# A change to a kernel

A Trainium2 kernel in raw Bass. Each change is traced through the code before it is run; then its result is given, and at the end why.

## The inputs

The reference program's inputs, by name, type and shape:

~~~text
x: float32 [128, 64, 128]
ctx_1024: float32 [128, 64, 128]
L0_attn_Wq: float32 [128, 128]
L0_attn_bq: float32 [128]
L0_attn_Wk: float32 [128, 128]
L0_attn_bk: float32 [128]
L0_attn_Wv: float32 [128, 128]
L0_attn_bv: float32 [128]
L0_ffn_gate_W: float32 [8, 128]
L0_ffn_w1_e: float32 [8, 128, 512]
L0_ffn_w3_e: float32 [8, 128, 512]
L0_ffn_w2_e: float32 [8, 512, 128]
L0_ffn_w1_s: float32 [8, 128, 64]
L0_ffn_w3_s: float32 [8, 128, 64]
L0_ffn_w2_s: float32 [8, 64, 128]
~~~

## The kernel

This version passes the check below. Parts that the changes do not touch are left out, as marked.

~~~python
from contextlib import ExitStack
import concourse.bass as bass
from concourse import mybir
F32 = mybir.dt.float32
BF16 = mybir.dt.bfloat16
I32 = mybir.dt.int32
U32 = mybir.dt.uint32
ACT = mybir.ActivationFunctionType
ALU = mybir.AluOpType
AX = mybir.AxisListType
ds = bass.ds
P = 128
B, S, D = 128, 64, 128
T = B * S
GT = 4
GN = GT * P
NG = T // GN
NT = T // P
GB = GN // S
E, F, K = 8, 512, 2
FC = F // P
NS, FS = 8, 64
SHARED = E
NB = T * K // P + E
EPS = 1e-5
Q_SCALE = float(D) ** -0.5
X_SCALE = 1.0 / S
ALPHA = 0.5
assert NS * FS == F and NB % 2 == 0 and NG % 2 == 0 and NT <= 256 and 2 * P <= 256 and NB <= 256
class Done:
    def __init__(self, engine, sem, before=0):
        self.engine, self.sem, self.before, self.n = engine, sem, before, 0
    def add(self, instruction):
        self.n += 1
        return instruction.then_inc(self.sem, 1)
    def wait(self):
        self.engine.wait_ge(self.sem, self.before + self.n)
    def link(self, instruction):
        self.add(instruction)
        self.wait()
class Turns:
    def __init__(self, engine, sem, name, first):
        self.engine, self.sem, self.count = engine, sem, engine.alloc_register(name)
        engine.reg_mov(self.count, first)
    def wait(self, value):
        if isinstance(value, int):
            self.engine.wait_ge(self.sem, value)
        else:
            self.engine.wait_ge(self.sem, self.engine.snap(self.count))
            self.engine.reg_add(self.count, self.count, 1)
def over(ap, n):
    return ap.unsqueeze(2).broadcast_to([ap.shape[0], ap.shape[1], n])
def across(ap, n):
    return ap.unsqueeze(1).broadcast_to([ap.shape[0], n, ap.shape[1]])
def decoder(nc, x, ctx, wq, bq, wk, bk, wv, bv, gate_w, w1_e, w3_e, w2_e, w1_s, w3_s, w2_s, out):
    stack = ExitStack()
    with stack:
        def sb(name, shape, dt=F32):
            return stack.enter_context(nc.sbuf_tensor(name, shape, dt))
        def sem(name):
            return stack.enter_context(nc.semaphore(name))
        bank = [stack.enter_context(nc.psum_tensor(f"bank{i}", [P, 512], F32)) for i in range(8)]
# ... lines 63 to 65 left out
        x2_rows = nc.dram_tensor("x2_rows", (T, D), F32, kind="Internal").ap()
        x2T_cols = nc.dram_tensor("x2T_cols", (D, T), F32, kind="Internal").ap()
        y_rows = nc.dram_tensor("y_rows", (T * K + NB * P, D), F32, kind="Internal").ap()
        def group_rows(rows, g):
            return rows[ds(g * GN, GN), :].rearrange("(j p) d -> p j d", p=P)
# ... lines 71 to 87 left out
def attention(nc, sem, bank, m):
# ... lines 89 to 95 left out
    with stack:
        def sb(name, shape, dt=F32):
            return stack.enter_context(nc.sbuf_tensor(name, shape, dt))
        def pair(name, shape, dt=F32):
            return [sb(f"{name}{n}", shape, dt) for n in range(2)]
        def sems(names):
            return [sem(n) for n in names.split()]
# ... lines 103 to 113 left out
        c_in = pair("c_in", [P, GT, D])
        xT = sb("xT", [P, GN])
        cT = sb("cT", [P, GN])
        x1T = sb("x1T", [P, GN])
        x2T = pair("x2T", [P, GN])
        eq = sb("eq", [P, GT, D])
        ek = pair("ek", [P, GB, S])
        ev = sb("ev", [P, GB, S])
        qT = pair("qT", [P, GN])
        vn = sb("vn", [P, GB, S])
        v = pair("v", [P, GT, D])
        sc_a = sb("sc_a", [P, GT, P])
# ... lines 126 to 129 left out
        x2 = pair("x2_", [P, GT, D])
        nmax = sb("nmax", [P, GT])
        kvmax = sb("kvmax", [P, 2, GB])
        kvneg = sb("kvneg", [P, 2, GB])
        kvbias = sb("kvbias", [P, 2, GB])
        sums = sb("sums", [P, GT + 2 * GB])
        rsum = pair("rsum", [P, GT + 2 * GB])
        st = pair("st", [P, GT, 6])
        mv = pair("mv", [P, GT, 2])
# ... lines 139 to 143 left out
        x_ld, r_ld, c_ld, stored = (sems(f"{n}0 {n}1") for n in ("x_ld", "r_ld", "c_ld", "stored"))
        xT_ps, xT_ok, q_ps, k_ps, v_ps, qmax_ok, kvmax_ok, kvneg_ok, kvbias_ok = sems(
            "xT_ps xT_ok q_ps k_ps v_ps qmax_ok kvmax_ok kvneg_ok kvbias_ok")
        eq_ok, ek_ok, ev_ok, rqk_ok, rv_ok, vn_ok, qT_ps, qT_ok, vT_ps, v_ok = sems(
            "eq_ok ek_ok ev_ok rqk_ok rv_ok vn_ok qT_ps qT_ok vT_ps v_ok")
        sa_ps, sa_ok, o1_ps, cT_ps, cT_ok, x1T_ps, x1T_ok, sx_ps, sx_ok, o2_ps = sems(
            "sa_ps sa_ok o1_ps cT_ps cT_ok x1T_ps x1T_ok sx_ps sx_ok o2_ps")
        y_ok, st_ok, mv_ok, ve_ok, rs_ok, xn_ok = (
            sems(f"{n}1 {n}2") for n in ("y_ok", "st_ok", "mv_ok", "ve_ok", "rs_ok", "xn_ok"))
        x2T_ps, x2T_ok, l_ps, vs_ok, ix_ok, top_ok = sems("x2T_ps x2T_ok l_ps vs_ok ix_ok top_ok")
        def tiles(b):
            return bank[b][:, :].rearrange("p (j n) -> p j n", j=GT)
        def batches(b):
            return bank[b][:, :].rearrange("p (j n) -> p j n", j=GB)
        def later(g, n):
            return not isinstance(g, int) or g >= n
        def steps(engine, step, first, stages):
            def at_of(j, par, known):
                def at(s):
                    if known is not None and not 0 <= known - s < NG:
                        return None
                    return (j * 2 + par - s, j + (par - s) // 2, (par - s) % 2)
                return at
            for i in range(first):
                step(at_of(i // 2, i % 2, i))
            with engine.Fori(first // 2, NG // 2) as j:
                for par in range(2):
                    step(at_of(j, par, None))
            for i in range(NG, NG + stages - 1):
                step(at_of(i // 2, i % 2, i))
        FIRST, STAGES = 6, 5
        PROJECT, SOFTEN, MIX, CROSS, ROUTE = range(STAGES)
        block = stack.enter_context(nc.Block())
        @block.sync
        def _(sp):
            for n, w in enumerate((m["wq"], m["wk"], m["wv"])):
                sp.dma_start(w_raw[:, n, :], w).then_inc(small_in, 16)
            sp.dma_start(gw_raw[:, :], gate_w).then_inc(small_in, 16)
            for j in range(GT):
                sp.dma_start(bq_row[:, j, :], bq.rearrange("(a n) -> a n", a=1)).then_inc(small_in, 16)
            sp.dma_start(bkv[:, 0:1], bk.rearrange("(n a) -> n a", a=1)).then_inc(small_in, 16)
            sp.dma_start(bkv[:, 1:2], bv.rearrange("(n a) -> n a", a=1)).then_inc(small_in, 16)
            def step(at):
                if now := at(0):
                    g, gj, gp = now
                    if later(g, 2):
                        sp.wait_ge(xT_ps, g - 1)
                    sp.dma_start(x_in[gp][:, :, :], group_rows(x_rows, g)).then_inc(x_ld[gp], 16)
                if now := at(6):
                    g, gj, gp = now
                    sp.wait_ge(x2T_ok, g + 1)
                    sp.dma_start(group_rows(x2_rows, g), x2[gp][:, :, :]).then_inc(stored[gp], 16)
                    sp.dma_start(x2_all[:, ds(g * GT, GT), :], x2[gp][:, :, :]).then_inc(stored[gp], 16)
                    sp.dma_start(x2T_cols[:, ds(g * GN, GN)], x2T[gp][:, :]).then_inc(stored[gp], 16)
                if now := at(2):
                    g, gj, gp = now
                    if later(g, 2):
                        sp.wait_ge(y_ok[0], g - 1)
                    sp.dma_start(x_res[gp][:, :, :], group_rows(x_rows, g)).then_inc(r_ld[gp], 16)
                if now := at(3):
                    g, gj, gp = now
                    if later(g, 2):
                        sp.wait_ge(o2_ps, g - 1)
                    sp.dma_start(c_in[gp][:, :, :], group_rows(ctx_rows, g)).then_inc(c_ld[gp], 16)
            steps(sp, step, FIRST, 7)
            for par in range(2):
                sp.wait_ge(stored[par], 48 * (NG // 2))
        @block.gpsimd
        def _(pool):
            c = Done(pool, consts)
            c.add(nc.gpsimd.memset(ident[:, :], 0.0))
            c.add(nc.gpsimd.memset(ones_row[:, :], 1.0))
            c.add(nc.gpsimd.memset(minus_half[:, :], -0.5))
            for mask, value in ((mask_a, Q_SCALE), (mask_x, X_SCALE)):
                c.add(nc.gpsimd.memset(mask[:, :], 0.0))
                c.wait()
                c.link(nc.gpsimd.memset(mask[0:S, 0:S], value))
                c.link(nc.gpsimd.memset(mask[S:P, S:P], value))
            c.wait()
            c.add(nc.gpsimd.affine_select(out=ident[:, :], in_=ident[:, :], compare_op=ALU.not_equal, fill=1.0,
                                          base=0, pattern=[[-1, P]], channel_multiplier=1))
            assert c.n == N_CONSTS
            def normalise(n, g, y, to):
                pool.wait_ge(ve_ok[n], g + 1)
                nc.gpsimd.tensor_tensor(rs[n][:, :], ve[n][:, :], minus_half[:, 0:GT], ALU.pow)
                nc.gpsimd.tensor_tensor(to[:, :, :], y[:, :, :], over(mv[n][:, :, 0], D),
                                        ALU.subtract).then_inc(rs_ok[n], 1)
                pool.wait_ge(rs_ok[n], g + 1)
                nc.gpsimd.tensor_tensor(to[:, :, :], to[:, :, :], over(rs[n][:, :], D),
                                        ALU.mult).then_inc(xn_ok[n], 1)
            def step(at):
                if now := at(MIX):
                    g, gj, gp = now
                    if later(g, 2):
                        pool.wait_ge(y_ok[1], g - 1)
                    normalise(0, g, y1, x1[gp])
                if now := at(CROSS):
                    g, gj, gp = now
                    if later(g, 2):
                        pool.wait_ge(stored[gp], 48 * gj)
                    normalise(1, g, y2, x2[gp])
                if now := at(SOFTEN):
                    g, gj, gp = now
                    pool.wait_ge(rv_ok, g + 1)
                    nc.gpsimd.tensor_tensor(vn[:, :, :], ev[:, :, :], over(rsum[gp][:, GT + GB:], S),
                                            ALU.mult).then_inc(vn_ok, 1)
            steps(pool, step, FIRST, STAGES)
        @block.tensor
        def _(pe):
            pe.wait_ge(small_in, 16 * 10)
            pe.wait_ge(consts, N_CONSTS)
            for n in range(3):
                nc.tensor.transpose(bank[0][:, n * D:(n + 1) * D], w_raw[:, n, :], ident[:, :])
            nc.tensor.transpose(bank[0][:, 3 * D:3 * D + E], gw_raw[:, :], ident[0:E, 0:E]).then_inc(wT_ps, 1)
            pe.wait_ge(wT_ok, 1)
            def transposes(b, of):
                for t in range(GT):
                    last = nc.tensor.transpose(bank[b][:, t * P:(t + 1) * P], of(t), ident[:, :])
                return last
            def products(b, lhsT, rhs):
                for t in range(GT):
                    last = nc.tensor.matmul(bank[b][:, t * P:(t + 1) * P], lhsT(t), rhs(t), start=True, stop=True)
                return last
            def two(ap, t):
                return ap[:, 2 * t:2 * t + 2, :].rearrange("p a s -> p (a s)")
            def step(at):
                project, soften, mix, cross, route = (at(s) for s in range(STAGES))
                if mix:
                    g, gj, gp = mix
                    pe.wait_ge(vn_ok, g + 1)
                    pe.wait_ge(qT_ok, g + 1)
                    transposes(0, lambda t: two(vn, t)).then_inc(vT_ps, 1)
                    if later(g, 1):
                        pe.wait_ge(y_ok[0], g)
                    products(4, lambda t: two(ek[gp], t), lambda t: qT[gp][:, t * P:(t + 1) * P]).then_inc(sa_ps, 1)
                if project:
                    g, gj, gp = project
                    pe.wait_ge(x_ld[gp], 16 * (gj + 1))
                    if mix:
                        pe.wait_ge(v_ok, g - 1)
                    elif soften:
                        pe.wait_ge(xT_ok, g)
                    transposes(0, lambda t: x_in[gp][:, t, :]).then_inc(xT_ps, 1)
                if cross:
                    g, gj, gp = cross
                    pe.wait_ge(c_ld[gp], 16 * (gj + 1))
                    if later(g, 1):
                        pe.wait_ge(sx_ok, g)
                    transposes(5, lambda t: c_in[gp][:, t, :]).then_inc(cT_ps, 1)
                    pe.wait_ge(xn_ok[0], g + 1)
                    if later(g, 1):
                        pe.wait_ge(y_ok[1], g)
                    transposes(6, lambda t: x1[gp][:, t, :]).then_inc(x1T_ps, 1)
                if soften:
                    g, gj, gp = soften
                    pe.wait_ge(eq_ok, g + 1)
                    if project:
                        pe.wait_ge(xT_ok, g + 2)
                    else:
                        pe.wait_ge(v_ok, g)
                    transposes(0, lambda t: eq[:, t, :]).then_inc(qT_ps, 1)
                if project:
                    g, gj, gp = project
                    pe.wait_ge(xT_ok, g + 1)
                    nc.tensor.matmul(bank[1][:, :], ones_row[:, :], bq_row[:, :, :].rearrange("a j d -> a (j d)"),
                                     start=True, stop=False)
                    for t in range(GT):
                        last = nc.tensor.matmul(bank[1][:, t * P:(t + 1) * P], xT[:, t * P:(t + 1) * P],
                                                wT[:, 0, :], start=False, stop=(t == GT - 1))
                    last.then_inc(q_ps, 1)
                if mix:
                    g, gj, gp = mix
                    pe.wait_ge(v_ok, g + 1)
                    pe.wait_ge(sa_ok, g + 1)
                    products(4, lambda t: sc_a[:, t, :], lambda t: v[gp][:, t, :]).then_inc(o1_ps, 1)
                if cross:
                    g, gj, gp = cross
                    pe.wait_ge(cT_ok, g + 1)
                    pe.wait_ge(x1T_ok, g + 1)
                    products(5, lambda t: cT[:, t * P:(t + 1) * P],
                             lambda t: x1T[:, t * P:(t + 1) * P]).then_inc(sx_ps, 1)
                if route:
                    g, gj, gp = route
                    pe.wait_ge(xn_ok[1], g + 1)
                    if later(g, 1):
                        pe.wait_ge(top_ok, g)
                    transposes(7, lambda t: x2[gp][:, t, :]).then_inc(x2T_ps, 1)
                if project:
                    g, gj, gp = project
                    if later(g, 1):
                        pe.wait_ge(ek_ok, g)
                    nc.tensor.matmul(bank[2][:, :], wT[:, 1, :], xT[:, :], start=True, stop=True).then_inc(k_ps, 1)
                if cross:
                    g, gj, gp = cross
                    pe.wait_ge(sx_ok, g + 1)
                    products(6, lambda t: sc_x[:, t, :], lambda t: c_in[gp][:, t, :]).then_inc(o2_ps, 1)
                if route:
                    g, gj, gp = route
                    pe.wait_ge(x2T_ok, g + 1)
                    for t in range(GT):
                        last = nc.tensor.matmul(bank[7][:, t * E:(t + 1) * E], x2T[gp][:, t * P:(t + 1) * P],
                                                gwT[:, :], start=True, stop=True)
                    last.then_inc(l_ps, 1)
                if project:
                    g, gj, gp = project
                    if later(g, 1):
                        pe.wait_ge(ev_ok, g)
                    nc.tensor.matmul(bank[3][:, :], wT[:, 2, :], xT[:, :], start=True, stop=True).then_inc(v_ps, 1)
            steps(pe, step, FIRST, STAGES)
        @block.scalar
        def _(act):
            act.wait_ge(x_ld[1], 16)
            act.dma_start(w1[:, 0:E, :], m["w1_e"].rearrange("e d f -> d e f")).then_inc(weights_in, 16)
            act.dma_start(w3[:, 0:E, :], m["w3_e"].rearrange("e d f -> d e f")).then_inc(weights_in, 16)
            act.dma_start(w1[:, SHARED, :].rearrange("d (n f) -> d n f", n=NS),
                          m["w1_s"].rearrange("n d f -> d n f")).then_inc(weights_in, 16)
            act.dma_start(w3[:, SHARED, :].rearrange("d (n f) -> d n f", n=NS),
                          m["w3_s"].rearrange("n d f -> d n f")).then_inc(weights_in, 16)
            for e in range(E):
                act.dma_start(w2[:, e, :].rearrange("p (c d) -> p c d", c=FC),
                              m["w2_e"][e].rearrange("(c p) d -> p c d", p=P)).then_inc(weights_in, 16)
            act.dma_start(w2[:, SHARED, :].rearrange("p (c d) -> p c d", c=FC),
                          m["w2_s"].rearrange("n f d -> (n f) d").rearrange("(c p) d -> p c d", p=P)
                          ).then_inc(weights_in, 16)
            act.wait_ge(wT_ps, 1)
            nc.scalar.activation(wT[:, :, :].rearrange("p a d -> p (a d)"), bank[0][:, 0:3 * D], ACT.Copy)
            nc.scalar.activation(gwT[:, :], bank[0][:, 3 * D:3 * D + E], ACT.Copy).then_inc(wT_ok, 1)
            def exps(n, e):
                for b in range(GB):
                    col = GT + n * GB + b
                    last = nc.scalar.activation(e[:, b, :], batches(2 + n)[:, b, :], ACT.Exp,
                                                bias=kvbias[:, n, b:b + 1], accum_out=sums[:, col:col + 1])
                return last
            def step(at):
                project, soften, mix, cross, route = (at(s) for s in range(STAGES))
                if mix:
                    g, gj, gp = mix
                    act.wait_ge(vT_ps, g + 1)
                    nc.scalar.activation(v[gp][:, :, :].rearrange("p t d -> p (t d)"), bank[0][:, :],
                                         ACT.Copy).then_inc(v_ok, 1)
                if project:
                    g, gj, gp = project
                    act.wait_ge(xT_ps, g + 1)
                    nc.scalar.activation(xT[:, :], bank[0][:, :], ACT.Copy).then_inc(xT_ok, 1)
                if soften:
                    g, gj, gp = soften
                    act.wait_ge(qmax_ok, g + 1)
                    for t in range(GT):
                        last = nc.scalar.activation(eq[:, t, :], tiles(1)[:, t, :], ACT.Exp, bias=nmax[:, t:t + 1],
                                                    accum_out=sums[:, t:t + 1])
                    last.then_inc(eq_ok, 1)
                if cross:
                    g, gj, gp = cross
                    act.wait_ge(cT_ps, g + 1)
                    nc.scalar.activation(cT[:, :], bank[5][:, :], ACT.Copy).then_inc(cT_ok, 1)
                    act.wait_ge(x1T_ps, g + 1)
                    nc.scalar.activation(x1T[:, :], bank[6][:, :], ACT.Copy).then_inc(x1T_ok, 1)
                if soften:
                    g, gj, gp = soften
                    act.wait_ge(kvbias_ok, g + 1)
                    exps(0, ek[gp]).then_inc(ek_ok, 1)
                if route:
                    g, gj, gp = route
                    act.wait_ge(x2T_ps, g + 1)
                    if later(g, 2):
                        act.wait_ge(stored[gp], 48 * gj)
                    nc.scalar.activation(x2T[gp][:, :], bank[7][:, :], ACT.Copy).then_inc(x2T_ok, 1)
                if soften:
                    g, gj, gp = soften
                    exps(1, ev).then_inc(ev_ok, 1)
            steps(act, step, FIRST, STAGES)
            act.wait_ge(weights_in, 16 * (5 + E))
        @block.vector
        def _(dve):
            st_turn = [Turns(dve, st_ok[n], f"n_st{n}", 5 - n) for n in range(2)]
            l_turn = Turns(dve, l_ps, "n_l", 3)
            vs_turn = Turns(dve, vs_ok, "n_vs", 3)
            def stats(n, g, y):
                dve.wait_ge(y_ok[n], g + 1)
                for t in range(GT):
                    last = nc.vector.bn_stats(st[n][:, t, :], y[:, t, :])
                last.then_inc(st_ok[n], 1)
                st_turn[n].wait(g + 1)
                for t in range(GT):
                    last = nc.vector.bn_aggr(mv[n][:, t, :], st[n][:, t, :])
                last.then_inc(mv_ok[n], 1)
                dve.wait_ge(mv_ok[n], g + 1)
                nc.vector.tensor_scalar(ve[n][:, :], mv[n][:, :, 1], EPS, None, ALU.add).then_inc(ve_ok[n], 1)
            def step(at):
                project, soften, mix, cross, route = (at(s) for s in range(STAGES))
                if mix:
                    g, gj, gp = mix
                    dve.wait_ge(sa_ps, g + 1)
                    nc.vector.tensor_tensor(sc_a[:, :, :], tiles(4), across(mask_a[:, :], GT),
                                            ALU.mult).then_inc(sa_ok, 1)
                if soften:
                    g, gj, gp = soften
                    dve.wait_ge(ek_ok, g + 1)
                    nc.vector.reciprocal(rsum[gp][:, 0:GT + GB], sums[:, 0:GT + GB]).then_inc(rqk_ok, 1)
                if mix:
                    g, gj, gp = mix
                    dve.wait_ge(o1_ps, g + 1)
                    dve.wait_ge(r_ld[gp], 16 * (gj + 1))
                    if later(g, 1):
                        dve.wait_ge(xn_ok[0], g)
                    for t in range(GT):
                        last = nc.vector.scalar_tensor_tensor(y1[:, t, :], tiles(4)[:, t, :], rsum[gp][:, t:t + 1],
                                                              x_res[gp][:, t, :], ALU.mult, ALU.add)
                    last.then_inc(y_ok[0], 1)
                if cross:
                    g, gj, gp = cross
                    dve.wait_ge(sx_ps, g + 1)
                    nc.vector.tensor_tensor(sc_x[:, :, :], tiles(5), across(mask_x[:, :], GT),
                                            ALU.mult).then_inc(sx_ok, 1)
                if mix:
                    g, gj, gp = mix
                    stats(0, g, y1)
                if project:
                    g, gj, gp = project
                    dve.wait_ge(q_ps, g + 1)
                    nc.vector.reduce_max(nmax[:, :], tiles(1), AX.X, negate=True).then_inc(qmax_ok, 1)
                if soften:
                    g, gj, gp = soften
                    dve.wait_ge(rqk_ok, g + 1)
                    dve.wait_ge(qT_ps, g + 1)
                    nc.vector.tensor_tensor(qT[gp][:, :].rearrange("p (b s) -> p b s", b=GB), batches(0),
                                            over(rsum[gp][:, GT:GT + GB], S), ALU.mult).then_inc(qT_ok, 1)
                if cross:
                    g, gj, gp = cross
                    dve.wait_ge(o2_ps, g + 1)
                    if later(g, 1):
                        dve.wait_ge(xn_ok[1], g)
                    nc.vector.tensor_tensor(y2[:, :, :], tiles(6), x1[gp][:, :, :], ALU.add).then_inc(y_ok[1], 1)
                    stats(1, g, y2)
                if project:
                    g, gj, gp = project
                    dve.wait_ge(k_ps, g + 1)
                    nc.vector.reduce_max(kvmax[:, 0, :], batches(2), AX.X)
                if soften:
                    g, gj, gp = soften
                    dve.wait_ge(ev_ok, g + 1)
                    nc.vector.reciprocal(rsum[gp][:, GT + GB:], sums[:, GT + GB:]).then_inc(rv_ok, 1)
                if project:
                    g, gj, gp = project
                    dve.wait_ge(v_ps, g + 1)
                    nc.vector.reduce_max(kvmax[:, 1, :], batches(3), AX.X).then_inc(kvmax_ok, 1)
                if route:
                    g, gj, gp = route
                    l_turn.wait(g + 1)
                    for t in range(GT):
                        last = nc.vector.max(vs[:, t, :], bank[7][:, t * E:(t + 1) * E])
                    last.then_inc(vs_ok, 1)
                if project:
                    g, gj, gp = project
                    dve.wait_ge(kvmax_ok, g + 1)
                    for n in range(2):
                        last = nc.vector.tensor_scalar(kvneg[:, n, :], kvmax[:, n, :], bkv[:, n:n + 1], -1.0,
                                                       ALU.add, ALU.mult)
                    last.then_inc(kvneg_ok, 1)
                if route:
                    g, gj, gp = route
                    vs_turn.wait(g + 1)
                    for t in range(GT):
                        last = nc.vector.max_index(ix[:, t, :], vs[:, t, :], bank[7][:, t * E:(t + 1) * E])
                    last.then_inc(ix_ok, 1)
                if project:
                    g, gj, gp = project
                    dve.wait_ge(kvneg_ok, g + 1)
                    for n in range(2):
                        last = nc.vector.tensor_scalar(kvbias[:, n, :], kvneg[:, n, :], bkv[:, n:n + 1], None, ALU.add)
                    last.then_inc(kvbias_ok, 1)
                if route:
                    g, gj, gp = route
                    dve.wait_ge(ix_ok, g + 1)
                    nc.vector.tensor_copy(top_v[:, ds(g * GT, GT), :], vs[:, :, :])
                    nc.vector.tensor_copy(top_i[:, ds(g * GT, GT), :], ix[:, :, 0:K]).then_inc(top_ok, 1)
            steps(dve, step, FIRST, STAGES)
N_CONSTS = 10
def routing(nc, sem, bank, m):
    w1, w3, w2, x2_all, x2T_cols = m["w1"], m["w3"], m["w2"], m["x2_all"], m["x2T_cols"]
    top_v, top_i, gates = m["top_v"], m["top_i"], m["gates"]
    src_tab, dst_tab, w_at = m["src_tab"], m["dst_tab"], m["w_at"]
    stack = ExitStack()
    with stack:
        def sb(name, shape, dt=F32):
            return stack.enter_context(nc.sbuf_tensor(name, shape, dt))
        NK = NT * K
        OH = GT * K
        iota_e = sb("iota_e", [P, E])
        before_m = sb("before_m", [P, P], BF16)
        ones_bf = sb("ones_bf", [P, P], BF16)
        ones_f = sb("ones_f", [P, NT])
        iota_row = sb("iota_row", [P, P], BF16)
        iota_blk = sb("iota_blk", [P, NB], BF16)
        first_slot = sb("first_slot", [P, NB])
        unused_row = sb("unused_row", [P, NB])
        tile_no = sb("tile_no", [P, NT])
        row_code = sb("row_code", [P, K])
        e8 = sb("e8", [P, NT, 8])
        ex8 = sb("ex8", [P, NT, 8])
        den = sb("den", [P, NT])
        rden = sb("rden", [P, NT])
        pick = [sb(f"pick{k}", [P, NT, E]) for k in range(K)]
        both = sb("both", [P, NT, E], BF16)
        cnt = sb("cnt", [P, E])
        cnt_i = [sb(f"cnt_i{n}", [P, E], I32) for n in range(2)]
        padded = sb("padded", [P, E])
        end = sb("end", [P, E])
        start = sb("start", [P, E])
        upto = sb("upto", [P, NT, E])
        pos = [sb(f"pos{n}", [P, NT, E]) for n in range(2)]
        hit = sb("hit", [P, NT, E])
        slot = sb("slot", [P, NT, K])
        slot_i = sb("slot_i", [P, NK], I32)
        slot_b = sb("slot_b", [P, NK], I32)
        slot_r = sb("slot_r", [P, NK], I32)
        blk = sb("blk", [P, NK])
        row = sb("row", [P, NK])
        own = [sb(f"own{n}", [P, NB]) for n in range(2)]
        oh_row = [sb(f"oh_row{n}", [P, P], BF16) for n in range(4)]
        oh_blk = [sb(f"oh_blk{n}", [P, 2, NB], BF16) for n in range(4)]
        sg = [sb(f"sg{n}", [P, GN]) for n in range(2)]
        hT = [sb(f"hT{n}", [P, FC, GN]) for n in range(2)]
        tab = [sb(f"tab{n}", [P, NB]) for n in range(5)]
        x2T = [sb(f"r_x2T{n}", [P, GN]) for n in range(2)]
        consts = sem("r_consts")
        x_ld = [sem(f"r_x_ld{n}") for n in range(2)]
        exp_in = sem("r_exp_in")
        exp_ok = sem("r_exp_ok")
        both_ok = sem("r_both_ok")
        ranks_ps = sem("r_ranks_ps")
        pos_ok = sem("r_pos_ok")
        oh_ok = sem("r_oh_ok")
        oh_used = sem("r_oh_used")
        g_ps = sem("r_g_ps")
        u_ps = sem("r_u_ps")
        sg_ok = sem("r_sg_ok")
        hT_ok = sem("r_hT_ok")
        o_ps = sem("r_o_ps")
        added = sem("r_added")
        dve_self = sem("r_dve_self")
        def table(ap):
            return ap[:, :].rearrange("p (t e) -> p t e", e=E)
        block = stack.enter_context(nc.Block())
        def groups(engine, step):
            for g in range(2):
                step(g, 0, g, True)
            with engine.Fori(1, NG // 2) as j:
                for par in range(2):
                    step(j * 2 + par, j, par, False)
        @block.sync
        def _(sp):
            def step(g, j, par, first):
                if not first:
                    sp.wait_ge(u_ps, (g - 1) * FC)
                sp.dma_start(x2T[par][:, :], x2T_cols[:, ds(g * GN, GN)]).then_inc(x_ld[par], 16)
            groups(sp, step)
# ... lines 601 to 603 left out
            def iota(to, pattern, base, each):
                c.add(nc.gpsimd.iota(to, pattern, base=base, channel_multiplier=each,
                                     allow_small_or_imprecise_dtypes=True))
# ... lines 607 to 621 left out
        def _(pe):
# ... lines 623 to 628 left out
            def rows(g, par, first):
                pe.wait_ge(hT_ok, (g + 1) * FC)
                if not first:
                    pe.wait_ge(added, g)
                for t in range(GT):
                    for c in range(FC):
                        last = nc.tensor.matmul(bank[4 + par][:, t * P:(t + 1) * P], hT[par][:, c, t * P:(t + 1) * P],
                                                w2[:, SHARED, c * D:(c + 1) * D], start=(c == 0), stop=(c == FC - 1))
                last.then_inc(o_ps, 1)
            def step(g, j, par, first):
                pe.wait_ge(x_ld[par], 16 if first else 16 * (j + 1))
                for c in range(FC):
                    n = g * FC + c
                    for ps, done, w, b, used in ((g_ps, sg_ok, w1, 0, sg_ok), (u_ps, hT_ok, w3, 2, hT_ok)):
                        if not (first and par == 0 and c < 2):
                            pe.wait_ge(used, n - 1)
                        nc.tensor.matmul(bank[b + c % 2][:, :], w[:, SHARED, c * P:(c + 1) * P],
                                         x2T[par][:, :], start=True, stop=True).then_inc(ps, 1)
                    if c == 1 and not (first and par == 0):
                        rows(g - 1, 1 - par, first)
                for q in range(OH):
                    pe.wait_ge(oh_ok, g * OH + q + 1)
                    start = first and par == 0 and q == 0
                    nc.tensor.matmul(bank[6][:, 0:2 * NB], oh_row[q % 4][:, :],
                                     oh_blk[q % 4][:, :, :].rearrange("p a n -> p (a n)"),
                                     start=start, stop=True, skip_group_check=True).then_inc(oh_used, 1)
# ... lines 655 to 657 left out
        def _(act):
            act.wait_ge(exp_in, 1)
            nc.scalar.activation(ex8[:, :, :], e8[:, :, :], ACT.Exp).then_inc(exp_ok, 1)
            def step(g, j, par, first):
                for c in range(FC):
                    n = g * FC + c
                    act.wait_ge(g_ps, n + 1)
                    if not (first and par == 0 and c < 2):
                        act.wait_ge(hT_ok, n - 1)
                    nc.scalar.activation(sg[c % 2][:, :], bank[c % 2][:, :], ACT.Silu).then_inc(sg_ok, 1)
            groups(act, step)
        @block.vector
        def _(dve):
# ... lines 671 to 707 left out
            def one_hots(g, first):
                for q in range(OH):
                    n = g * OH + q
                    if not (first and q < 4):
                        dve.wait_ge(oh_used, n - 3)
                    nc.vector.tensor_scalar(oh_row[q % 4][:, :], iota_row[:, :], row[:, ds(n, 1)], None, ALU.is_equal)
                    nc.vector.tensor_scalar(oh_blk[q % 4][:, 0, :], iota_blk[:, :], blk[:, ds(n, 1)],
                                            row_code[:, q % K:q % K + 1], ALU.is_equal, ALU.mult)
                    nc.vector.tensor_scalar(oh_blk[q % 4][:, 1, :], iota_blk[:, :], blk[:, ds(n, 1)],
                                            tile_no[:, ds(g * GT + q // K, 1)], ALU.is_equal, ALU.mult
                                            ).then_inc(oh_ok, 1)
            def add(g, par):
                dve.wait_ge(o_ps, g + 1)
                at = x2_all[:, ds(g * GT, GT), :].rearrange("p t d -> p (t d)")
                nc.vector.scalar_tensor_tensor(at, bank[4 + par][:, :], ALPHA / NS, at, ALU.mult,
                                               ALU.add).then_inc(added, 1)
            def step(g, j, par, first):
                for c in range(FC):
                    n = g * FC + c
                    dve.wait_ge(sg_ok, n + 1)
                    dve.wait_ge(u_ps, n + 1)
                    nc.vector.tensor_tensor(hT[par][:, c, :], sg[c % 2][:, :], bank[2 + c % 2][:, :],
                                            ALU.mult).then_inc(hT_ok, 1)
                    if c == 2 and not (first and par == 0):
                        add(g - 1, 1 - par)
                one_hots(g, first and par == 0)
            groups(dve, step)
            add(NG - 1, 1)
            dve.wait_ge(exp_ok, 1)
            c.link(nc.vector.reduce_sum(den[:, :], ex8[:, :, :], AX.X))
            c.link(nc.vector.reciprocal(rden[:, :], den[:, :]))
            for k in range(K):
                c.add(nc.vector.scalar_tensor_tensor(gates[:, k, :], rden[:, :], 1.0 - ALPHA, ex8[:, :, k],
# ... lines 741 to 760 left out
R_CONSTS = 11
R_SELF = 2 + 6 + E + 1 + 2 * K + 1 + 4
def experts(nc, sem, bank, m):
# ... lines 764 to 767 left out
    with stack:
        def sb(name, shape, dt=F32):
            return stack.enter_context(nc.sbuf_tensor(name, shape, dt))
        src = [sb(f"src{n}", [P, 1], U32) for n in range(2)]
        dst = [sb(f"dst{n}", [P, 1], U32) for n in range(2)]
        xg = [sb(f"xg{n}", [P, D]) for n in range(2)]
        xT = [sb(f"e_xT{n}", [P, P]) for n in range(2)]
        sg = [sb(f"e_sg{n}", [P, F]) for n in range(2)]
        h = [sb(f"e_h{n}", [P, F]) for n in range(2)]
# ... lines 777 to 780 left out
        scattered = [sem(f"e_scattered{n}") for n in range(2)]
        xT_ps = sem("e_xT_ps")
        xT_ok = sem("e_xT_ok")
        g_ps = sem("e_g_ps")
        u_ps = sem("e_u_ps")
# ... lines 786 to 792 left out
        def steps(engine, step):
            for b in range(4):
                step(b, b // 2, b % 2)
            with engine.Fori(2, NB // 2 - 2) as j:
                for par in range(2):
                    step(j * 2 + par, j, par, inner=True)
            for b in range(NB - 4, NB + 1):
                step(b, b // 2, b % 2)
# ... lines 801 to 804 left out
            def gather(b, par):
                src_turn.wait(b + 1)
                nc.gpsimd.indirect_dma_start(xg[par][:, :], None, x2_rows,
                                             bass.IndirectOffsetOnAxis(src[par][:, 0:1], 0)
                                             ).then_inc(gathered[par], 16)
            def scatter(b, par):
                y_turn.wait(b + 1)
                nc.gpsimd.indirect_dma_start(y_rows, bass.IndirectOffsetOnAxis(dst[par][:, 0:1], 0),
                                             y[par][:, :], None).then_inc(scattered[par], 16)
            for b in range(3):
                gather(b, b % 2)
            def step(b, j, par, inner=False):
                if inner or b + 3 < NB:
                    gather(b + 3, 1 - par)
                if inner or b >= 1:
                    scatter(b - 1, 1 - par)
# ... lines 821 to 824 left out
        def _(pe):
            def transposes_x(par, gathers):
                pe.wait_ge(gathered[par], 16 * gathers)
                nc.tensor.transpose(bank[7][:, 0:P], xg[par][:, :], ident[:, :]).then_inc(xT_ps, 1)
            transposes_x(0, 1)
            def step(b, j, par, inner=False):
                other = 1 - par
                if inner or b + 1 < NB:
                    pe.wait_ge(xT_ok, b + 1)
                    transposes_x(other, j + 1 + par)
                here = inner or b < NB
                if here:
                    at = pe.value_load(w_at[0:1, ds(b, 1)], min_val=0, max_val=(E - 1) * F)
                    pe.wait_ge(xT_ok, b + 1)
                    if inner or b >= 2:
                        pe.wait_ge(sg_ok, b - 1)
                    nc.tensor.matmul(bank[par][:, :], xT[par][:, :],
                                     w1[:, :, :].rearrange("p e f -> p (e f)")[:, ds(at, F)],
                                     start=True, stop=True).then_inc(g_ps, 1)
                if inner or b >= 1:
                    pe.wait_ge(h_ok, b)
                    if inner or b >= 3:
                        pe.wait_ge(hT_ok, b - 2)
                    for c in range(FC):
                        last = nc.tensor.transpose(bank[4 + other][:, c * P:(c + 1) * P],
                                                   h[other][:, c * P:(c + 1) * P], ident[:, :])
                    last.then_inc(hT_ps, 1)
                if here:
                    if inner or b >= 2:
                        pe.wait_ge(h_ok, b - 1)
                    nc.tensor.matmul(bank[2 + par][:, :], xT[par][:, :],
                                     w3[:, :, :].rearrange("p e f -> p (e f)")[:, ds(at, F)],
                                     start=True, stop=True).then_inc(u_ps, 1)
                if inner or b >= 1:
                    before = pe.value_load(w_at[0:1, ds(b - 1, 1)], min_val=0, max_val=(E - 1) * F)
                    pe.wait_ge(hT_ok, b)
                    if inner or b >= 2:
                        pe.wait_ge(y_ok, b - 1)
                    for c in range(FC):
                        last = nc.tensor.matmul(bank[6][:, 0:D], hT[other][:, c * P:(c + 1) * P],
                                                w2[:, :, :].rearrange("p e f -> p (e f)")[:, ds(before + c * D, D)],
                                                start=(c == 0), stop=(c == FC - 1))
                    last.then_inc(y_ps, 1)
            steps(pe, step)
        @block.scalar
        def _(act):
            def step(b, j, par, inner=False):
                other = 1 - par
                if inner or b >= 1:
                    act.wait_ge(hT_ps, b)
                    nc.scalar.activation(hT[other][:, :], bank[4 + other][:, :], ACT.Copy).then_inc(hT_ok, 1)
                if inner or b < NB:
                    act.wait_ge(g_ps, b + 1)
                    if inner or b >= 2:
                        act.wait_ge(h_ok, b - 1)
                    nc.scalar.activation(sg[par][:, :], bank[par][:, :], ACT.Silu).then_inc(sg_ok, 1)
            steps(act, step)
        @block.vector
        def _(dve):
            def stage(b, par):
                nc.vector.tensor_copy(src[par][:, :], src_tab[:, ds(b, 1)]).then_inc(src_ok, 1)
            def take_x(b, par):
                dve.wait_ge(xT_ps, b + 1)
                nc.vector.tensor_copy(xT[par][:, :], bank[7][:, 0:P]).then_inc(xT_ok, 1)
            stage(0, 0)
            stage(1, 1)
            take_x(0, 0)
            stage(2, 0)
            def step(b, j, par, inner=False):
                other = 1 - par
                if inner or b + 1 < NB:
                    take_x(b + 1, other)
                if inner or b + 3 < NB:
                    stage(b + 3, other)
                if inner or b >= 1:
                    dve.wait_ge(y_ps, b)
                    if inner or b >= 3:
                        dve.wait_ge(scattered[other], 16 * (j if par else j - 1))
                    nc.vector.tensor_copy(dst[other][:, :], dst_tab[:, ds(b - 1, 1)])
                    nc.vector.tensor_copy(y[other][:, :], bank[6][:, 0:D]).then_inc(y_ok, 1)
                if inner or b < NB:
                    dve.wait_ge(sg_ok, b + 1)
                    dve.wait_ge(u_ps, b + 1)
                    nc.vector.tensor_tensor(h[par][:, :], sg[par][:, :], bank[2 + par][:, :],
                                            ALU.mult).then_inc(h_ok, 1)
            steps(dve, step)
def combine(nc, sem, bank, m):
# ... lines 912 to 914 left out
    with stack:
        def sb(name, shape, dt=F32):
            return stack.enter_context(nc.sbuf_tensor(name, shape, dt))
# ... lines 918 to 936 left out
        def _(sp):
            def load(g, par):
                sp.dma_start(yk[par][:, :, :, :].rearrange("p t k d -> p t (k d)"),
                             both[ds(g * GN, GN), :].rearrange("(t p) d -> p t d", p=P)).then_inc(y_ld[par], 16)
            for g in range(2):
                load(g, g)
            with sp.Fori(1, NG // 2) as j:
                for par in range(2):
                    g = j * 2 + par
                    sp.wait_ge(z_ok, g - 1)
                    load(g, par)
        @block.gpsimd
        def _(pool):
            with pool.Fori(0, NG // 2) as j:
                for par in range(2):
                    pool.wait_ge(ve_ok, j * 2 + par + 1)
                    nc.gpsimd.tensor_tensor(rs[par][:, :], ve[par][:, :], minus_half[:, 0:GT],
                                            ALU.pow).then_inc(rs_ok, 1)
        @block.vector
        def _(dve):
            st_turn = Turns(dve, st_ok, "n_f_st", 4)
            def sums(g, j, par, before):
                c = Done(dve, dve_self, before)
                dve.wait_ge(y_ld[par], 16 * (j + 1))
# ... lines 961 to 981 left out
            def normalise(g, j, par, early):
                dve.wait_ge(rs_ok, g + 1)
                if not early:
                    dve.wait_ge(stored[par], 16 * j)
                for t in range(GT):
                    last = nc.vector.tensor_scalar(res[par][:, t, :], z[par][:, t, :], mv[par][:, t, 0:1],
                                                   rs[par][:, t:t + 1], ALU.subtract, ALU.mult)
                last.then_inc(res_ok, 1)
            sums(0, 0, 0, 0)
            sums(1, 0, 1, N_SUMS)
            normalise(0, 0, 0, True)
            sums(2, 1, 0, 2 * N_SUMS)
            normalise(1, 0, 1, True)
            with dve.Fori(1, NG // 2 - 1) as j:
                sums(j * 2 + 1, j, 1, (j * 2 + 1) * N_SUMS)
                normalise(j * 2, j, 0, False)
                sums(j * 2 + 2, j + 1, 0, (j * 2 + 2) * N_SUMS)
                normalise(j * 2 + 1, j, 1, False)
            j = NG // 2 - 1
            sums(NG - 1, j, 1, (NG - 1) * N_SUMS)
            normalise(NG - 2, j, 0, False)
            normalise(NG - 1, j, 1, False)
        @block.scalar
        def _(act):
            with act.Fori(0, NG // 2) as j:
                for par in range(2):
                    g = j * 2 + par
                    act.wait_ge(res_ok, g + 1)
                    act.dma_start(group_rows(out_rows, g), res[par][:, :, :]).then_inc(stored[par], 16)
            for n in range(2):
                act.wait_ge(stored[n], 16 * (NG // 2))
N_SUMS = 2 * GT
_INS = ["x", "ctx_1024", "L0_attn_Wq", "L0_attn_bq", "L0_attn_Wk", "L0_attn_bk", "L0_attn_Wv", "L0_attn_bv",
        "L0_ffn_gate_W", "L0_ffn_w1_e", "L0_ffn_w3_e", "L0_ffn_w2_e", "L0_ffn_w1_s", "L0_ffn_w3_s", "L0_ffn_w2_s"]
def kernel(**inputs):
# ... lines 1017 to 1022 left out
    for name in _INS:
        a = _np.ascontiguousarray(inputs[name])
        arrays[f"in_{name}_dram"] = a
        args.append(nc.dram_tensor(f"in_{name}_dram", a.shape, _mybir.dt.from_np(a.dtype), kind="ExternalInput").ap())
    out = nc.dram_tensor("out_0_dram", (B, S, D), _mybir.dt.float32, kind="ExternalOutput").ap()
# ... lines 1028 to 1031 left out
~~~

## The check

Each version is built for the chip and then run in the instruction-level simulator with its race detector on. The run must end, and the outputs must be finite and agree with the reference within bounds. A version can fail by a data race, a semaphore race, a deadlock, NaN or inf, wrong values, a read of memory that it has not written, or a refusal by the build. The simulator fills memory that was never written with NaN and refuses most reads of bytes that still belong to an earlier tile. The race detector takes semaphore waits and drains, with what follows from them, as order. Queue order serves between TensorE's matmuls and transposes, except in the row-tile case below; on another engine it does not order a compute instruction's write after an earlier compute instruction's read, whatever the distance. It also counts as data races, when nothing orders them, two engines on one PSUM bank and 32-partition quadrant, reads included; two matmuls from different row tiles of one tiling mode into one bank and quadrant; and two Pool instructions in which different Q7 cores both read or both write the same 16 partitions, the cores being counted from each operand's start partition. A wait on an engine's compute instruction covers its earlier compute instructions. Most reads of SBUF or PSUM bytes last written under another tensor's name are refused, padding included.

## Change 1, to the kernel above

~~~diff
--- before.py
+++ after.py
@@ -270,18 +270,14 @@
                 project, soften, mix, cross, route = (at(s) for s in range(STAGES))
                 if mix:
                     g, gj, gp = mix
-                    pe.wait_ge(vn_ok, g + 1)
                     pe.wait_ge(qT_ok, g + 1)
-                    transposes(0, lambda t: two(vn, t)).then_inc(vT_ps, 1)
                     if later(g, 1):
                         pe.wait_ge(y_ok[0], g)
                     products(4, lambda t: two(ek[gp], t), lambda t: qT[gp][:, t * P:(t + 1) * P]).then_inc(sa_ps, 1)
                 if project:
                     g, gj, gp = project
                     pe.wait_ge(x_ld[gp], 16 * (gj + 1))
-                    if mix:
-                        pe.wait_ge(v_ok, g - 1)
-                    elif soften:
+                    if soften and not mix:
                         pe.wait_ge(xT_ok, g)
                     transposes(0, lambda t: x_in[gp][:, t, :]).then_inc(xT_ps, 1)
                 if cross:
@@ -294,17 +290,17 @@
                     if later(g, 1):
                         pe.wait_ge(y_ok[1], g)
                     transposes(6, lambda t: x1[gp][:, t, :]).then_inc(x1T_ps, 1)
-                if soften:
-                    g, gj, gp = soften
-                    pe.wait_ge(eq_ok, g + 1)
+                if mix:
+                    g, gj, gp = mix
+                    pe.wait_ge(vn_ok, g + 1)
                     if project:
-                        pe.wait_ge(xT_ok, g + 2)
-                    else:
-                        pe.wait_ge(v_ok, g)
-                    transposes(0, lambda t: eq[:, t, :]).then_inc(qT_ps, 1)
+                        pe.wait_ge(xT_ok, g + 3)
+                    transposes(0, lambda t: two(vn, t)).then_inc(vT_ps, 1)
                 if project:
                     g, gj, gp = project
                     pe.wait_ge(xT_ok, g + 1)
+                    if soften:
+                        pe.wait_ge(eq_ok, g)
                     nc.tensor.matmul(bank[1][:, :], ones_row[:, :], bq_row[:, :, :].rearrange("a j d -> a (j d)"),
                                      start=True, stop=False)
                     for t in range(GT):
@@ -322,6 +318,12 @@
                     pe.wait_ge(x1T_ok, g + 1)
                     products(5, lambda t: cT[:, t * P:(t + 1) * P],
                              lambda t: x1T[:, t * P:(t + 1) * P]).then_inc(sx_ps, 1)
+                if soften:
+                    g, gj, gp = soften
+                    pe.wait_ge(eq_ok, g + 1)
+                    if mix:
+                        pe.wait_ge(v_ok, g)
+                    transposes(0, lambda t: eq[:, t, :]).then_inc(qT_ps, 1)
                 if route:
                     g, gj, gp = route
                     pe.wait_ge(xn_ok[1], g + 1)
@@ -376,15 +378,6 @@
                 return last
             def step(at):
                 project, soften, mix, cross, route = (at(s) for s in range(STAGES))
-                if mix:
-                    g, gj, gp = mix
-                    act.wait_ge(vT_ps, g + 1)
-                    nc.scalar.activation(v[gp][:, :, :].rearrange("p t d -> p (t d)"), bank[0][:, :],
-                                         ACT.Copy).then_inc(v_ok, 1)
-                if project:
-                    g, gj, gp = project
-                    act.wait_ge(xT_ps, g + 1)
-                    nc.scalar.activation(xT[:, :], bank[0][:, :], ACT.Copy).then_inc(xT_ok, 1)
                 if soften:
                     g, gj, gp = soften
                     act.wait_ge(qmax_ok, g + 1)
@@ -392,6 +385,15 @@
                         last = nc.scalar.activation(eq[:, t, :], tiles(1)[:, t, :], ACT.Exp, bias=nmax[:, t:t + 1],
                                                     accum_out=sums[:, t:t + 1])
                     last.then_inc(eq_ok, 1)
+                if project:
+                    g, gj, gp = project
+                    act.wait_ge(xT_ps, g + 1)
+                    nc.scalar.activation(xT[:, :], bank[0][:, :], ACT.Copy).then_inc(xT_ok, 1)
+                if mix:
+                    g, gj, gp = mix
+                    act.wait_ge(vT_ps, g + 1)
+                    nc.scalar.activation(v[gp][:, :, :].rearrange("p t d -> p (t d)"), bank[0][:, :],
+                                         ACT.Copy).then_inc(v_ok, 1)
                 if cross:
                     g, gj, gp = cross
                     act.wait_ge(cT_ps, g + 1)
@@ -436,10 +438,6 @@
                     dve.wait_ge(sa_ps, g + 1)
                     nc.vector.tensor_tensor(sc_a[:, :, :], tiles(4), across(mask_a[:, :], GT),
                                             ALU.mult).then_inc(sa_ok, 1)
-                if soften:
-                    g, gj, gp = soften
-                    dve.wait_ge(ek_ok, g + 1)
-                    nc.vector.reciprocal(rsum[gp][:, 0:GT + GB], sums[:, 0:GT + GB]).then_inc(rqk_ok, 1)
                 if mix:
                     g, gj, gp = mix
                     dve.wait_ge(o1_ps, g + 1)
@@ -458,6 +456,10 @@
                 if mix:
                     g, gj, gp = mix
                     stats(0, g, y1)
+                if soften:
+                    g, gj, gp = soften
+                    dve.wait_ge(ek_ok, g + 1)
+                    nc.vector.reciprocal(rsum[gp][:, 0:GT + GB], sums[:, 0:GT + GB]).then_inc(rqk_ok, 1)
                 if project:
                     g, gj, gp = project
                     dve.wait_ge(q_ps, g + 1)
~~~

### Trace

1. Hunks in order.
- PE `mix`: the vT transposes (bank 0, `vn`, `vT_ps`) and their `vn_ok` wait leave the top of the trip.
- PE `project`: the x transposes lose the `v_ok` wait. The `xT_ok` wait stays only for "soften and not mix".
- PE middle: the `eq` transposes leave. The vT transposes arrive with `xT_ok, g + 3`. The q matmul (bank 1) gains `eq_ok, g`.
- PE after `sx_ps`: the `eq` transposes arrive (bank 0, `qT_ps`) with `v_ok, g`.
- ACT: the v and xT copies move below the `eq` exps, xT first.
- DVE: the reciprocal of `sums[:, 0:GT + GB]` (`rqk_ok`) moves from before `y1` to after `stats(0, ...)`.

2. Stage offsets: in trip i, project is i, soften i-1, mix i-2, cross i-3 and route i-4. Bank 0 now goes x, vT, qT.
- The x transposes of trip i follow the qT transposes of group i-2. `pe.wait_ge(qT_ok, g + 1)` with g = i-2 asks for i-1, which is DVE's read of exactly that group.
- Trip 1 has no mix and waits `xT_ok >= 1`.
- vT waits `xT_ok >= i+1`, the copy of group i.
- qT waits `v_ok >= i-1`, the copy of group i-2. In trip 1 there is no mix, but the q matmul already waited `xT_ok >= 2`.
- In trip NG, with no project, qT_ok >= NG-1 precedes vT, and `v_ok >= NG-1` precedes qT.

Bank 0 is ordered throughout.

3. Bank 1: can the q matmul of group i overwrite scores that ACT still reads? `pe.wait_ge(eq_ok, g)` asks for i, and group i-1's exps are the i-th increment. DVE's maximum precedes those exps through `qmax_ok`. `nmax` is rewritten only after `q_ps`, hence after the same exps. Both are ordered.

4. `vn`: Pool writes group i-1 in trip i after `rv_ok >= i`. That follows `ev_ok >= i`, whose exps stand behind ACT's v copy of trip i, which waited `vT_ps >= i-1`. The late vT read is therefore covered. `xT` is rewritten after `xT_ps >= i+1`, behind the earlier k and v matmuls on PE, where the Trainium skill's TensorE page says matmuls complete in program order.

5. `sums`: ACT writes columns 0 to 3 for group i-1 at the head of trip i, after `qmax_ok >= i`. DVE issues that maximum in trip i-1, now after the reciprocal of group i-2. The moved block lets the wait cover that read.

6. `eq` is a single buffer: `eq = sb("eq", [P, GT, D])`. Does anything hold ACT's write of group i-1 until PE has read group i-2? Formerly `act.wait_ge(xT_ps, g + 1)` stood before the exps, and those x transposes came after the previous trip's `eq` transposes on PE. Now the exps come first, and only `qmax_ok >= i` precedes them within the trip.

7. Trip 2 by hand, writing group 1 of `eq`. PE in trip 1 issues the x transposes, the q matmul of group 1 (`q_ps` = 2), then `transposes(0, lambda t: eq[:, t, :])` for group 0. DVE in trip 1 does the reciprocal, waits `q_ps >= 2`, takes the maximum (`qmax_ok` = 2), and only afterwards waits `qT_ps >= 1`. So `qmax_ok >= 2` follows the q matmul, which is ahead of the `eq` read, and says nothing of the read itself.

8. Do ACT's older waits help? By the end of trip 1 ACT has waited `xT_ps >= 2` (before the read on PE) and `kvbias_ok >= 1` (DVE trip 0). Neither follows the group 0 `qT_ps`. The PE read and the ACT write of the same `eq` bytes are unordered.

9. Other trips. In trip 3, the previous trip adds `vT_ps >= 1` and, through DVE, `o1_ps >= 1`; both lie before the `eq` transposes on PE. In trip 4, `cT_ps`, `x1T_ps` and `sx_ps` lie before them as well. From trip 5, ACT's previous trip waited `x2T_ps`, whose transposes stand after the `eq` transposes, so the gap closes. Trips 2, 3 and 4 are straight-line code (`FIRST` = 6) and stay open.

10. Is there a cycle? PE's q matmul of trip i needs `eq_ok >= i`, hence `qmax_ok >= i` from DVE trip i-1, which needs o1, sx and `ek_ok >= i-1` from trip i-1. ACT's `ek` in that trip stands behind copies whose PE transposes come earlier. Every wait points backwards, so no deadlock appears.

11. Weighing: bank 0, bank 1, `vn` and `sums` are ordered; shapes and operands are unchanged. The `eq` overwrite in trip 2 has no semaphore path after PE's read, whatever the timing, so a race report on `eq` is expected first.

Verdict before the run: it fails with a data race (chance of passing: 4 in 100).

### Result

The version failed with a data race.

~~~text
RaceCondition: Single-core race (core 0)
WRITE(eq) without proper synchronization with prior op READ(eq) which is PE instruction #25, but this WRITE is only synchronized with PE instructions through #24.
Prior Instruction I-413 :  PE Matmult wait:S[eq_ok]>=1 out=[dt.float32@bank0_set:[[512, 128], [1, 128]]] in=[dt.float32@ident_set:[[128, 128], [1, 128]], dt.float32@eq_set:[[512, 128], [1, 128]]] start_tensor_calc=True stop_tensor_calc=True is_transpose=True tile_size=(128, 128) tile_position=(0, 0) 
Current Instruction I-1046 : ACT Activation wait:S[qmax_ok]>=2 out=[dt.float32@eq_set:[[512, 128], [1, 128]], dt.float32@sums_set:[[20, 128], [1, 1]]] in=[dt.float32@bank1_set:[[512, 128], [1, 128]], dt.float32@nmax_set:[[4, 128], [1, 1]], 1, 0] func=ActivationFunctionType.Exp 
~~~

## Trying a fix

Steps 6 to 8 found it: I-1046 is ACT's exp with qmax_ok>=2, I-413 the PE transpose #25 reading eq, and PE is known only through #24. The exps need `qT_ps >= g` in front, since `qT_ps` rides on the transposes that read eq.

~~~diff
--- before.py
+++ after.py
@@ -382,4 +382,6 @@
                     g, gj, gp = soften
                     act.wait_ge(qmax_ok, g + 1)
+                    if later(g, 1):
+                        act.wait_ge(qT_ps, g)
                     for t in range(GT):
                         last = nc.scalar.activation(eq[:, t, :], tiles(1)[:, t, :], ACT.Exp, bias=nmax[:, t:t + 1],
~~~

For group g the exps now follow the g-th increment of `qT_ps`, attached to the last eq transpose of group g-1 in the previous trip, so trips 2, 3 and 4 close. That PE trip needs only ACT copies and exps already issued, so no cycle arises. The next increment itself needs the new `eq_ok`, so the count is safe. Banks 0 and 1, `vn`, `ev`, `sums` and `nmax` were retraced as ordered; a missed hidden race is the remaining risk. Chance of passing: 90 in 100.

The patched version passed the check.

The run confirms that `act.wait_ge(qT_ps, g)` closes the race on `eq` and that no second fault or deadlock appears in the check; the patched version was not run on a chip. It cures the fault and keeps every moved block. The sentence before the run that PE's trip needs only ACT copies and exps is too narrow: up to the `eq` transposes that trip also waits on loads, DVE and Pool, but none of these needs the exps that now wait. From trip 5 the wait repeats order that `x2T_ps` already gave. Placing DVE's `qT` block ahead of `reduce_max` into `nmax` is another place to mend, not tried.

## Why change 1 failed

The check wants a write ordered after an earlier read on another engine. Before the change both the `xT_ps` wait ahead of the exps and the `qmax_ok` wait covered the `eq` read, as PE issued the `eq` transposes ahead of the q matmul. The change put the exps ahead of the first wait, and the `eq` transposes behind the q matmul, so the second no longer covers them either. The Trainium skill's architecture page calls unsynchronised access by independent engines a real hazard, so a chip is exposed too; whether values would go wrong there is not run.

The trace in hindsight. The trace's verdict was right. Step 7 decided it, and steps 6 and 8 hold: the remaining waits on ACT can be met before PE's read of `eq`.

Step 5 is right that the wait covers the read of `sums`, but wrong to credit the moved block: the reciprocal already stood ahead of that maximum before the change.

The failing run confirms trip 2. The open gaps in trips 3 and 4 rest on the trace, as the run stopped at the first. The patched version passes with the bank 0, bank 1, `vn` and `sums` orders of steps 2 to 5 kept, and with no deadlock, as step 10 held.

To carry over. When a wait is moved below a write, or a read is moved past an increment that stood for it, ask which buffer overwrites that order also protected. Then check whether some remaining wait follows the last read of that buffer, by the read's own increment or by one ordered after it, including in the early pipeline trips.
